# A change to a kernel

A Trainium2 kernel in raw Bass. Each change is traced through the code before it is run; then its result is given, and at the end why.

## The inputs

From the reference program:

~~~python
kernel_name = 'mk_sandwich_d2_jaxref_r8_a6b464'
~~~

The reference program's inputs, by name, type and shape:

~~~text
L0_attn_x: float32 [8, 256, 256]
L0_attn_Wq: float32 [256, 256]
L0_attn_Wk: float32 [256, 256]
L0_attn_Wv: float32 [256, 256]
L0_attn_Wo: float32 [256, 256]
L0_ffn_Wr: float32 [64, 256]
L0_ffn_router_bias: float32 [64]
L0_ffn_affinity: float32 [64, 4]
L0_ffn_te_W1: float32 [128, 256]
L0_ffn_te_b1: float32 [128]
L0_ffn_te_W2: float32 [4, 128]
L0_ffn_te_b2: float32 [4]
L0_ffn_Wg: float32 [64, 256, 64]
L0_ffn_Wu: float32 [64, 256, 64]
L0_ffn_Wd: float32 [64, 64, 256]
L0_ffn_Sg: float32 [2, 256, 256]
L0_ffn_Su: float32 [2, 256, 256]
L0_ffn_Sd: float32 [2, 256, 256]
L1_attn_Wq: float32 [128, 256]
L1_attn_Wk: float32 [128, 256]
L1_attn_Wv: float32 [256, 256]
L1_attn_Wog: float32 [256, 256]
L1_attn_Wig: float32 [8, 256]
L1_attn_big: float32 [8]
L1_attn_Wfg: float32 [8, 256]
L1_attn_bfg: float32 [8]
L1_attn_gamma: float32 [8, 32]
L1_attn_Wout: float32 [256, 256]
L1_ffn_w_gate: float32 [256, 1024]
L1_ffn_w_up: float32 [256, 1024]
L1_ffn_w_down: float32 [1024, 256]
~~~

## The kernel

This version passes the check below. Parts that the changes do not touch are left out, as marked.

~~~python
from contextlib import ExitStack
import numpy as np
import concourse.bass as bass
from concourse import mybir
ALU = mybir.AluOpType
ACT = mybir.ActivationFunctionType
AXX = mybir.AxisListType.X
F32 = mybir.dt.float32
F32R = mybir.dt.float32r
BF16 = mybir.dt.bfloat16
U32 = mybir.dt.uint32
P = 128
NB, T, D = 8, 256, 256
NT = NB * T // P
KC = D // P
NPASS = 2
NU = 2
NUNIT = NPASS * NU
H0, HD0 = 16, 16
H1, QK1, DV1 = 8, 16, 32
E, FE, TOPK, ND = 64, 64, 4, 4
NPAIR = E // 2
NSH = 4
NJ = NPAIR + NSH
RING = 4
BW = 2 * KC * P + D
NI = 8
STEPS = NUNIT * NI
CAP = 15.0
NEG = -3.0e38
LN_EPS, HEAD_EPS = 1e-5, 1e-6
class Chain:
    def __init__(self, eng, sem, base=0):
        self.eng, self.sem, self.base, self.n = eng, sem, base, 0
    def __call__(self, ins):
        self.n += 1
        ins.then_inc(self.sem, 1)
        self.eng.wait_ge(self.sem, self.base + self.n)
def build(nc, io, out):
    ctx = ExitStack()
    with ctx:
        def sb(name, shape, dt=F32):
            return ctx.enter_context(nc.sbuf_tensor(name, shape, dt))
        def sem(name):
            return ctx.enter_context(nc.semaphore(name))
        S = [ctx.enter_context(nc.psum_tensor(f"S{i}", [P, 512], F32)) for i in range(4)]
        T0 = ctx.enter_context(nc.psum_tensor("T0", [P, 512], F32))
        T1 = ctx.enter_context(nc.psum_tensor("T1", [P, 512], F32))
        Z = ctx.enter_context(nc.psum_tensor("Z", [P, 512], F32))
        O = ctx.enter_context(nc.psum_tensor("O", [P, 512], F32))
        TB = [T0, T1]
# ... lines 52 to 54 left out
        identb = sb("identb", [P, P], BF16)
        mask_ts = sb("mask_ts", [P, P], BF16)
# ... lines 57 to 69 left out
            def view(shape, dt=F32):
                n = int(np.prod(shape[1:]))
                words = n if dt in (F32, U32) else (n + 1) // 2
                v = arena[0:shape[0], at[0]:at[0] + words]
                at[0] += words
                assert at[0] * 4 <= nbytes, (name, at[0] * 4)
                if dt != F32:
                    v = v.bitcast(dt)
                if len(shape) == 3:
                    v = v.rearrange("p (a b) -> p a b", b=shape[2])
                if len(shape) == 4:
                    v = v.rearrange("p (a b c) -> p a b c", b=shape[2], c=shape[3])
                return v
            def rewind():
                at[0] = 0
            return view, rewind
        view, rewind = views("attn_w", 24 * 1024)
# ... lines 87 to 102 left out
        bfg15 = view([H1, 1])
        raw = sb("raw", [P, RING, BW])
        parts = sb("parts", [P, NI * 2 * BW + 4096], F32R)
        wpart = parts[:, 0:4 * BW].rearrange("p (a k w) -> p a k w", a=2, k=2)
        selE = parts[:, 4 * BW:4 * BW + E * FE].rearrange("p (e f) -> p e f", e=E)
        hp = parts[:, NI * 2 * BW:NI * 2 * BW + 2048].rearrange("p (m k t) -> p m k t", m=2, k=2)
        cpart = parts[:, NI * 2 * BW + 2048:]
        words = [0]
        def in_parts(n):
            words[0] += 2 * KC * n
            return parts[:, words[0] - 2 * KC * n:words[0]].rearrange("p (k c w) -> p k c w", k=2, c=KC)
        wq_p, wk_p, wv_p, wo_p, xn_p, z_p = (in_parts(n) for n in (512, 512, D, D, T, T))
        lastw = parts[:, 0:NI * 2 * BW].rearrange("p (n k w) -> p n k w", n=NI, k=2)
        hsp = parts[:, NI * 2 * BW:].rearrange("p (k j t) -> p k j t", k=2, j=4)
        te1 = sb("te1", [P, KC, P])
        te_b1 = sb("te_b1", [P, 1])
        te2 = sb("te2", [P, ND])
        te_b2 = sb("te_b2", [NB, ND])
        aff = sb("aff", [ND, E])
        rbias = sb("rbias", [P, E])
        lg_all = sb("lg_all", [P, NT, E])
        xmT = sb("xmT", [P, KC, NB])
        view, rewind = views("work", 42 * 1024)
        xn = view([P, 2, D])
        xnT = view([P, KC, T])
        tmp = view([P, 2, D])
        qT = view([P, 4, T])
        kT = view([P, 4, T])
        vpad = view([P, 2, H0, 2 * HD0])
        prob = [view([P, 2, 384]) for _ in range(3)]
        probT = [view([P, 2, 384]) for _ in range(2)]
        negmax = view([P, 2, H0])
        rowsum = view([P, 2, H0])
        xn2 = view([P, 2, D])
        xn2T = view([P, KC, T])
        rewind()
        tdx = view([ND, NB, P])
        eye2 = view([P, E])
        lg = view([P, NT, E])
        rsel = view([P, NT, E])
# ... lines 143 to 153 left out
        hf = [view([P, 512]) for _ in range(2)]
        tmp2 = view([P, 2, D])
        hb = view([P, 4, 512])
        ab = view([P, 4, 512])
        c1 = view([P, 1, 512], BF16)
        c2 = view([P, 2, 512], BF16)
        c3 = view([P, 3, 512], BF16)
        tallies = [view([P, 512], BF16) for _ in range(2)]
        rewind()
        view([P, 2, D])
        view([P, KC, T])
        view([P, 2, D])
        q1 = view([P, 2, T])
        k1 = view([P, 2, T])
        v1 = view([P, 2, H1, DV1 + 1])
        eo = view([P, 2, D])
        gi = view([H1, T])
        gf = view([H1, T])
        gls = view([H1, T])
        gF = view([H1, T])
        gm = view([H1, T])
        gAf = view([H1, T])
        gG = view([H1, T])
        ones1 = view([H1, T])
        gcol = view([P, 2, H1])
        em = view([P, 2, H1])
# ... lines 180 to 205 left out
        def hold(eng, name):
            eng.sem_inc(s[name], 1)
        def halves(bank):
            return bank[:].rearrange("p (a b) -> p a b", b=T)
        def bc(ap, shape):
            return ap.to_broadcast(shape)
# ... lines 212 to 224 left out
            def blocks(source, n, load):
                for j in range(n):
                    if not (isinstance(load, int) and load + j < RING):
                        sp.wait_ge(s["f_wl"], load + j - RING + 1)
                    sp.dma_start(raw[:, j % RING, :], source[j]).then_inc(s[f"w_raw{j % RING}"], 16)
# ... lines 230 to 241 left out
        def _(pool):
# ... lines 243 to 262 left out
            def ln_event(event, cp):
                pool.wait_ge(s["ln_mv"], event + 1)
                hold(pool, "turn_p")
                cp(pool.tensor_scalar(veps[:], mv[:, :, 1], LN_EPS, None, ALU.add))
                pool.tensor_tensor(rstd[:], veps[:], mhalf[:, 0:2], ALU.pow).then_inc(s["ln_rs"], 1)
# ... lines 268 to 282 left out
            def head_event(b, cp):
                pool.wait_ge(s["c_hv"], b + 1)
                hold(pool, "turn_p")
                cp(pool.tensor_scalar(hv, hv, 1.0 / DV1, HEAD_EPS, ALU.mult, ALU.add))
                pool.tensor_tensor(hv, hv, mhalf[:], ALU.pow).then_inc(s["c_hr"], 1)
# ... lines 288 to 304 left out
            for i in range(STEPS + 4):
                u, n = divmod(i, NI)
                if i >= 4:
                    k = i - 4
                    pool.wait_ge(s["d_hh"], k + 1)
                    pool.tensor_tensor(hsp[:, 1, k % 4, :], hb[:, k % 4, :], hsp[:, 0, k % 4, :],
                                       ALU.subtract).then_inc(s["d_hl"], 1)
                if i < STEPS and u and n in (5, 6):
                    ln_event(base + 2 * (u - 1) + n - 5, cp)
            for k in range(2):
                ln_event(base + 2 * (NUNIT - 1) + k, cp)
        @block.scalar
        def _(act):
            def input_copy(b):
                act.wait_ge(s["a_xt"], b + 1)
                act.activation(xn_p[:, 0], halves(O), ACT.Copy).then_inc(s["a_xtc"], 1)
            def query_copies(b, groups):
                for g in groups:
                    act.wait_ge(s["a_qk"], b * 4 + g + 1)
                    act.activation(qT[:, g, :], S[g][:, 0:T], ACT.Copy, scale=0.25).then_inc(s["a_q"], 1)
            def exponentials(b, u):
                act.wait_ge(s["a_mx"], b * 8 + u + 1)
                if u >= 3:
                    act.wait_ge(s["a_pt"], b * 8 + u - 2)
                for r in range(2):
                    h = 2 * u + r
                    bank = S[2 * (u % 2) + r]
                    act.activation(prob[u % 3][:, r, 0:128], bank[:, 0:128], ACT.Exp, bias=negmax[:, 0, h:h + 1],
                                   accum_out=rowsum[:, 0, h:h + 1])
                    last = act.activation(prob[u % 3][:, r, 128:384], bank[:, 128:384], ACT.Exp,
                                          bias=negmax[:, 1, h:h + 1], accum_out=rowsum[:, 1, h:h + 1])
                last.then_inc(s["a_exp"], 1)
            def next_input_copies(b):
                act.wait_ge(s["a_x2t"], b + 1)
                act.activation(xn2T, halves(O), ACT.Copy).then_inc(s["a_x2c"], 1)
                act.activation(xr[:, 0, :, bass.ds(b * T, T)], halves(O), ACT.Copy).then_inc(s["a_xall"], 1)
            def attention(b, first, last):
                for u in range(8):
                    exponentials(b, u)
                    if u == 4 and not first:
                        next_input_copies(b - 1)
                    if u == 6 and not last:
                        input_copy(b + 1)
                if not last:
                    query_copies(b + 1, range(4))
                act.wait_ge(s["a_pv"], b * 8 + 8)
                act.activation(z_p[:, 0], halves(Z), ACT.Copy).then_inc(s["a_ztc"], 1)
            act.wait_ge(s["w_a"], 80)
            for w, wp in ((wq0, wq_p), (wk0, wk_p), (wv0, wv_p), (wo0, wo_p)):
                act.activation(wp[:, 0], w, ACT.Copy).then_inc(s["a_wh"], 1)
            input_copy(0)
            query_copies(0, range(4))
# ... lines 357 to 362 left out
            act.wait_ge(s["w_te"], 96)
            act.activation(h1T[:], S[0][:, 0:NB], ACT.Gelu, bias=te_b1[:, 0:1], scale=1.0 / T).then_inc(s["t_h1c"], 1)
            act.wait_ge(s["t_sub"], 1)
            act.activation(td[:], tl[:], ACT.Exp).then_inc(s["t_exp"], 1)
            act.wait_ge(s["r_sub"], 1)
            act.activation(comb, lg, ACT.Exp).then_inc(s["r_exp"], 1)
            def high_weights(load, j):
                act.wait_ge(s[f"w_raw{j % RING}"], 16 * ((load + j) // RING + 1))
                if load + j >= 2:
                    act.wait_ge(s["f_blk"], load + j - 1)
                act.activation(wpart[:, j % 2, 0, :], raw[:, j % RING, :], ACT.Copy).then_inc(s["f_wh"], 1)
            def experts(p):
                for n in range(NU * NJ):
                    j, m = n // NU, n % NU
                    act.wait_ge(s["f_g"], p * NU * NJ + n + 1)
                    if p * NU * NJ + n >= 2:
                        act.wait_ge(s["f_h"], p * NU * NJ + n - 1)
                    act.activation(sgl[m], S[m][:], ACT.Silu).then_inc(s["f_sg"], 1)
                    act.wait_ge(s["f_h"], p * NU * NJ + n + 1)
                    act.activation(hp[:, m, 0, :], hf[m], ACT.Copy).then_inc(s["f_hh"], 1)
                    if m == 0 and p * NJ + j + 1 < NPASS * NJ:
                        high_weights(0, p * NJ + j + 1)
            high_weights(0, 0)
            for p in range(NPASS):
                experts(p)
                act.wait_ge(s["f_blk"], (p + 1) * NJ)
                for k, bank in enumerate((T0, T1, Z, O)):
                    if p:
                        act.wait_ge(s["f_added"], (p - 1) * 4 + k + 1)
                    act.activation(rows_sb[k], bank[:], ACT.Copy).then_inc(s["f_rows"], 1)
            def input_copy1(b):
                act.wait_ge(s["c_xt"], b + 1)
                act.activation(xnT, halves(T0), ACT.Copy).then_inc(s["c_xtc"], 1)
            def gate_functions(b):
                act.wait_ge(s["c_gt"], b + 1)
                act.activation(gi, T1[0:H1, 0:T], ACT.Tanh, bias=big15, scale=1.0 / CAP)
                act.activation(gf, T1[32:32 + H1, 0:T], ACT.Tanh, bias=bfg15, scale=1.0 / CAP).then_inc(s["c_tanh"], 1)
                act.wait_ge(s["c_tanh"], b + 1)
                act.activation(gf, gf, ACT.Exp, scale=-CAP).then_inc(s["c_ef"], 1)
                act.wait_ge(s["c_ef"], b + 1)
                act.activation(gls, gf, ACT.Ln, bias=1.0).then_inc(s["c_ls"], 1)
            def query_copies1(b):
                for g in range(2):
                    act.wait_ge(s["c_qk"], b * 2 + g + 1)
                    act.activation(q1[:, g, :], S[g][:, 0:T], ACT.Copy, scale=0.25).then_inc(s["c_q"], 1)
            def output_gate(b):
                act.wait_ge(s["c_vog"], b + 1)
                act.activation(eo, halves(S[3]), ACT.Exp, scale=-1.0).then_inc(s["c_eo"], 1)
                act.wait_ge(s["c_gcol"], b + 1)
                act.activation(em, T1[:, 16:32].rearrange("p (a b) -> p a b", b=H1), ACT.Exp,
                               scale=-1.0).then_inc(s["c_em"], 1)
            def final_input_copy(b):
                act.wait_ge(s["c_x4t"], b + 1)
                act.activation(xr[:, 0, :, bass.ds(b * T, T)], halves(T0), ACT.Copy).then_inc(s["c_xhi"], 1)
            def last_high_weights(n):
                act.wait_ge(s["w_ffn"], 16 * (n // RING + 1))
                act.activation(lastw[:, n, 0, :], raw[:, n % RING, :], ACT.Copy).then_inc(s["f_wh"], 1)
            def mlstm(b, first, last):
                for h in range(H1):
# ... lines 422 to 436 left out
                act.wait_ge(s["c_hoT"], b + 1)
                act.activation(hT, halves(T0), ACT.Copy).then_inc(s["c_hoTc"], 1)
                if not last:
                    output_gate(b + 1)
# ... lines 441 to 449 left out
            def silu(i):
                act.wait_ge(s["d_g"], i + 1)
                if i >= 2:
                    act.wait_ge(s["d_h"], i - 1)
                act.activation(sgl[i % 2], S[i % 2][:], ACT.Silu).then_inc(s["d_sg"], 1)
            def magnitudes(i):
                act.wait_ge(s["d_h"], i + 1)
                if i % 4 == 0 and i:
                    act.wait_ge(s["d_cmp"], i // 4)
                act.activation(ab[:, i % 4, :], hb[:, i % 4, :], ACT.Abs).then_inc(s["d_abs"], 1)
            def high_hidden(i):
                act.wait_ge(s["d_hs"], i + 1)
                if i >= 4:
                    act.wait_ge(s["d_dn"], i - 3)
                act.activation(hsp[:, 0, i % 4, :], hb[:, i % 4, :], ACT.Copy).then_inc(s["d_hh"], 1)
            silu(0)
            for i in range(STEPS + 3):
# ... lines 467 to 475 left out
        def _(pe):
            def transposes(src, bank):
                for t in range(2):
                    for c in range(KC):
                        last = pe.transpose(bank[:, c * T + t * P:c * T + (t + 1) * P], src[:, t, c * P:(c + 1) * P],
                                            ident[:])
                return last
            def project(dst, lhs, rhs, t):
                for c in range(KC):
                    last = pe.matmul(dst, lhs[:, c, t * P:(t + 1) * P], rhs[:, c, :], start=(c == 0), stop=(c == KC - 1))
                return last
# ... lines 487 to 490 left out
            def input_transposes(b):
                pe.wait_ge(s["a_xn"], b + 1)
                transposes(xn, O).then_inc(s["a_xt"], 1)
            def three(dst, a, b, start, stop):
                pe.matmul(dst, a(0), b(0), start=start, stop=False, skip_group_check=True)
                pe.matmul(dst, a(0), b(1), start=False, stop=False, skip_group_check=True)
                return pe.matmul(dst, a(1), b(0), start=False, stop=stop, skip_group_check=True)
            def project_parts(dst, lhs, rhs, t):
                for c in range(KC):
                    last = three(dst, lambda k: lhs[:, k, c, t * P:(t + 1) * P], lambda k: rhs[:, k, c, :],
                                 c == 0, c == KC - 1)
                return last
            def project_qk(b, g):
                if g == 0:
                    pe.wait_ge(s["a_xtl"], b + 1)
                for w, o in ((wq_p, 0), (wk_p, T)):
                    for c in range(KC):
                        last = three(S[g][:, o:o + T], lambda k: w[:, k, c, g * P:(g + 1) * P],
                                     lambda k: xn_p[:, k, c, :], c == 0, c == KC - 1)
                last.then_inc(s["a_qk"], 1)
            def project_v(b):
                for t in range(2):
                    last = project_parts(O[:, t * D:(t + 1) * D], xn_p, wv_p, t)
                last.then_inc(s["a_vps"], 1)
            def scores(b, u):
                if u >= 2:
                    pe.wait_ge(s["a_exp"], b * 8 + u - 1)
                for r in range(2):
                    h = 2 * u + r
                    g, p0 = h // 4, 32 * (h % 4)
                    bank = S[2 * (u % 2) + r]
                    q, k = qT[p0:p0 + HD0, g, :], kT[p0:p0 + HD0, g, :]
                    pe.matmul(bank[:, 0:128], q[:, 0:128], k[:, 0:128], start=True, stop=False)
                    pe.matmul(bank[:, 0:128], identb[:], mask_ts[:], start=False, stop=True)
                    pe.matmul(bank[:, 128:384], q[:, 128:256], k, start=True, stop=True)
                    last = pe.matmul(bank[:, 256:384], identb[:], mask_ts[:], start=False, stop=True,
                                     skip_group_check=True)
                last.then_inc(s["a_sc"], 1)
            def prob_transposes(b, u, first):
                pe.wait_ge(s["a_norm"], b * 8 + u + 1)
                if u >= 1:
                    pe.wait_ge(s["a_ptc"], b * 8 + u)
                elif not first:
                    pe.wait_ge(s["a_yr"], b)
                for r in range(2):
                    for c in range(3):
                        last = pe.transpose(TB[r][:, c * P:(c + 1) * P], prob[u % 3][:, r, c * P:(c + 1) * P],
                                            ident[:])
                last.then_inc(s["a_pt"], 1)
            def values(b, u):
                pe.wait_ge(s["a_ptc"], b * 8 + u + 1)
                p0, o = 32 * (u % 4), (u // 4) * T
                for r in range(2):
                    h, pt = 2 * u + r, probT[u % 2][:, r, :]
                    pe.matmul(Z[p0:p0 + 32, o:o + T], vpad[:, 0, h, :], pt[:, 0:256], start=(r == 0), stop=True,
                              skip_group_check=True)
                    last = pe.matmul(Z[p0:p0 + 32, o + 128:o + T], vpad[:, 1, h, :], pt[:, 256:384], start=False,
                                     stop=True, skip_group_check=True)
                last.then_inc(s["a_pv"], 1)
            def next_input_transposes(b):
                pe.wait_ge(s["a_xn2"], b + 1)
                transposes(xn2, O).then_inc(s["a_x2t"], 1)
            def router_logits(b):
                pe.wait_ge(s["a_xall"], b + 2)
                for t in range(2):
                    last = project(O[:, t * E:(t + 1) * E], xn2T, wr, t)
                last.then_inc(s["a_lg"], 1)
            def attention(b, first, last):
                pe.wait_ge(s["a_q"], b * 4 + 4)
                pe.wait_ge(s["a_k"], b * 4 + 4)
                for u in range(11):
                    if u < 8:
                        scores(b, u)
                    if u == 0:
                        pe.wait_ge(s["a_v"], b + 1)
                    if 2 <= u <= 9:
                        prob_transposes(b, u - 2, first)
                    if u == 4 and not first:
                        next_input_transposes(b - 1)
                    if u == 6 and not first:
                        router_logits(b - 1)
                    if u == 7 and not last:
                        if not first:
                            pe.wait_ge(s["a_lgc"], b)
                        input_transposes(b + 1)
                    if u >= 3:
                        values(b, u - 3)
                    if u == 8 and not last:
                        pe.wait_ge(s["a_exp"], b * 8 + 7)
                        project_qk(b + 1, 0)
                        project_qk(b + 1, 1)
                    if u == 9 and not last:
                        pe.wait_ge(s["a_exp"], b * 8 + 8)
                        project_qk(b + 1, 2)
                        project_qk(b + 1, 3)
                if not last:
                    project_v(b + 1)
                pe.wait_ge(s["a_ztl"], b + 1)
                for t in range(2):
                    last_mm = project_parts(T1[:, t * D:(t + 1) * D], z_p, wo_p, t)
                last_mm.then_inc(s["a_y"], 1)
# ... lines 592 to 622 left out
            ROWS = (T0, T1, Z, O)
            def gate_up(bank, which, w, tok):
                for c in range(KC):
                    o = (which * KC + c) * P
                    last = three(bank[:], lambda k: w[:, k, o:o + P], lambda k: xr[:, k, c, tok],
                                 c == 0, c == KC - 1)
                return last
            def rows_down(m, h, w, first, final):
                for t in range(4):
                    bank, o = ROWS[2 * m + t // 2], (t % 2) * D
                    last = three(bank[:, o:o + D], lambda k: h(k)[:, t * P:(t + 1) * P], w,
                                 first and t % 2 == 0, final)
                return last
# ... lines 636 to 652 left out
                def down_unit(n):
                    j, m = n // NU, n % NU
                    pe.wait_ge(s["f_hl"], p * NU * NJ + n + 1)
                    if p and j == 0:
                        pe.wait_ge(s["f_rows"], (p - 1) * 4 + 2 * m + 2)
                    last = rows_down(m, lambda k: hp[:, m, k, :], lambda k: wpart[:, j % 2, k, 2 * KC * P:BW],
                                     j == 0, j == NJ - 1)
                    if m == NU - 1:
                        last.then_inc(s["f_blk"], 1)
# ... lines 662 to 668 left out
            def input_transposes1(b):
                pe.wait_ge(s["c_xn"], b + 1)
                transposes(xn, T0).then_inc(s["c_xt"], 1)
            def gates(b):
                pe.wait_ge(s["c_xtc"], b + 1)
                for c in range(KC):
                    last = pe.matmul(T1[0:32 + H1, 0:T], wgates[:, c, :], xnT[:, c, :], start=(c == 0),
                                     stop=(c == KC - 1))
                last.then_inc(s["c_gt"], 1)
            def projections(b):
                for g in range(2):
                    for w, o in ((wq1, 0), (wk1, T)):
                        for c in range(KC):
                            last = pe.matmul(S[g][:, o:o + T], w[:, c, g * P:(g + 1) * P], xnT[:, c, :],
                                             start=(c == 0), stop=(c == KC - 1))
                    last.then_inc(s["c_qk"], 1)
                for t in range(2):
                    project(S[2][:, t * D:(t + 1) * D], xnT, wv1, t)
                    last = project(S[3][:, t * D:(t + 1) * D], xnT, wog1, t)
                last.then_inc(s["c_vog"], 1)
            def gate_columns(b):
                pe.wait_ge(s["c_gates"], b + 1)
                hold(pe, "turn_t")
                for i, src in enumerate((gG, gm)):
                    for t in range(2):
                        o = (2 * i + t) * H1
                        last = pe.transpose(T1[:, o:o + H1], src[:, t * P:(t + 1) * P], ident[0:H1, 0:H1])
                last.then_inc(s["c_gT"], 1)
            def scores1(b, h):
                if h >= 2:
                    pe.wait_ge(s["c_w"], b * H1 + h - 1)
                g, p0 = h // 4, 32 * (h % 4)
                q, k = q1[p0:p0 + QK1, g, :], k1[p0:p0 + QK1, g, :]
                sc, dc = S[h % 2], S[2 + h % 2]
                pe.matmul(sc[:, 0:256], k[:, 0:128], q, start=True, stop=True)
                pe.matmul(sc[:, 256:384], k[:, 128:256], q[:, 128:256], start=True, stop=True)
                for o, t0 in ((0, 0), (256, 128)):
                    pe.matmul(dc[:, o:o + 256 - t0], sel1[:, h, :], gA[:, t0:256], start=True, stop=True)
                    last = pe.matmul(dc[:, o:o + 128], identb[:], mask_st[:], start=False, stop=True,
                                     skip_group_check=True)
                last.then_inc(s["c_sd"], 1)
            def values1(b, h):
                pe.wait_ge(s["c_w"], b * H1 + h + 1)
                o = h * (DV1 + 1)
                w = wt[h % 2]
                pe.matmul(Z[:, o:o + 33], w[:, 0:128], v1[:, 0, h, :], start=True, stop=True)
                pe.matmul(O[:, o:o + 33], w[:, 128:256], v1[:, 0, h, :], start=True, stop=False)
                return pe.matmul(O[:, o:o + 33], w[:, 256:384], v1[:, 1, h, :], start=False, stop=True)
            def final_input_transposes(b):
                pe.wait_ge(s["c_xn4"], b + 1)
                transposes(xn4, T0).then_inc(s["c_x4t"], 1)
            def hidden(i):
                u, n = divmod(i, NI)
                if i >= 2:
                    pe.wait_ge(s["d_sg"], i - 1)
                tok = slice(u * 512, (u + 1) * 512)
                gate_up(S[i % 2], 0, lastw[:, n], tok).then_inc(s["d_g"], 1)
                if i >= 2:
                    pe.wait_ge(s["d_h"], i - 1)
                gate_up(S[2 + i % 2], 1, lastw[:, n], tok).then_inc(s["d_u"], 1)
            def mlstm(b, first, last):
                pe.wait_ge(s["c_q"], b * 2 + 2)
                pe.wait_ge(s["c_k"], b * 2 + 2)
                pe.wait_ge(s["c_v"], b + 1)
                pe.wait_ge(s["c_em"], b + 1)
# ... lines 734 to 750 left out
                else:
                    pe.wait_ge(s["f_wl"], NPASS * NJ + NI)
                    pe.wait_ge(s["c_xall"], 3)
                    hidden(0)
# ... lines 755 to 771 left out
            def down2(i):
                u, n = divmod(i, NI)
                pe.wait_ge(s["d_hl"], i + 1)
                if n == 0 and u >= 2:
                    pe.wait_ge(s["d_x"], u - 1)
                rows_down(u % 2, lambda k: hsp[:, k, n % 4, :], lambda k: lastw[:, n, k, 2 * KC * P:BW],
                          n == 0, n == NI - 1).then_inc(s["d_dn"], 1)
            for i in range(STEPS + 5):
                if 2 <= i < STEPS:
# ... lines 781 to 784 left out
        def _(dve):
            def ln_stats(srcs, event, ch):
                ln_moments(srcs, ch)
                dve.wait_ge(s["ln_rs"], event + 1)
            def ln_moments(srcs, ch):
                hold(dve, "turn_v")
                for t, src in enumerate(srcs):
                    last = dve.bn_stats(st[:, t, :], src)
                ch(last)
                hold(dve, "turn_v")
                for t in range(2):
                    last = dve.bn_aggr(mv[:, t, :], st[:, t, :])
                last.then_inc(s["ln_mv"], 1)
            def ln_apply(dsts, srcs):
                for t, (dst, src) in enumerate(zip(dsts, srcs)):
                    last = dve.tensor_scalar(dst, src, mv[:, t, 0:1], rstd[:, t:t + 1], ALU.subtract, ALU.mult)
                return last
            def tile(i):
                return x_sb[:, bass.ds(i, 1), :].squeeze(1)
            dve.wait_ge(s["x_in"], 16)
            def input_stats(b, ch):
                ln_moments([tile(2 * b + t) for t in range(2)], ch)
            def input_norm(b):
                dve.wait_ge(s["ln_rs"], event(b) + 1)
                ln_apply([xn[:, t, :] for t in range(2)], [tile(2 * b + t) for t in range(2)]).then_inc(s["a_xn"], 1)
            def input_low(b):
                dve.wait_ge(s["a_xtc"], b + 1)
                dve.tensor_tensor(xn_p[:, 1], halves(O), xn_p[:, 0], ALU.subtract).then_inc(s["a_xtl"], 1)
            def output_low(b):
                dve.wait_ge(s["a_ztc"], b + 1)
                dve.tensor_tensor(z_p[:, 1], halves(Z), z_p[:, 0], ALU.subtract).then_inc(s["a_ztl"], 1)
            def key_copies(b):
                for g in range(4):
                    dve.wait_ge(s["a_q"], b * 4 + g + 1)
                    dve.tensor_copy(kT[:, g, :], S[g][:, T:2 * T]).then_inc(s["a_k"], 1)
            def value_copy(b):
                dve.wait_ge(s["a_vps"], b + 1)
                for r in range(2):
                    last = dve.tensor_copy(
                        vpad[:, :, r::2, r * HD0:(r + 1) * HD0].rearrange("p t h e -> p (t h) e"),
                        O[:].rearrange("p (t h r e) -> p (t h) r e", t=2, r=2, e=HD0)[:, :, r, :])
                last.then_inc(s["a_v"], 1)
            def maxima(b, u):
                dve.wait_ge(s["a_sc"], b * 8 + u + 1)
                for r in range(2):
                    h = 2 * u + r
                    bank = S[2 * (u % 2) + r]
                    dve.tensor_reduce(negmax[:, 0, h:h + 1], bank[:, 0:128], AXX, ALU.max, negate=True)
                    last = dve.tensor_reduce(negmax[:, 1, h:h + 1], bank[:, 128:384], AXX, ALU.max, negate=True)
                last.then_inc(s["a_mx"], 1)
            def normalise(b, u, ch):
                dve.wait_ge(s["a_exp"], b * 8 + u + 1)
                sums = rowsum[:, :, 2 * u:2 * u + 2]
                ch(dve.reciprocal(sums, sums))
                for r in range(2):
                    h, pr = 2 * u + r, prob[u % 3][:, r, :]
                    dve.tensor_scalar(pr[:, 0:128], pr[:, 0:128], rowsum[:, 0, h:h + 1], None, ALU.mult)
                    last = dve.tensor_scalar(pr[:, 128:384], pr[:, 128:384], rowsum[:, 1, h:h + 1], None, ALU.mult)
                last.then_inc(s["a_norm"], 1)
            def copies(b, u):
                dve.wait_ge(s["a_pt"], b * 8 + u + 1)
                for r in range(2):
                    last = dve.tensor_copy(probT[u % 2][:, r, :], TB[r][:, 0:384])
                last.then_inc(s["a_ptc"], 1)
            def output_stats(b, ch):
                dve.wait_ge(s["a_y"], b + 1)
                ln_moments([T1[:, t * D:(t + 1) * D] for t in range(2)], ch)
            def output_norm(b, ch):
                dve.wait_ge(s["ln_rs"], post_event(b) + 1)
                ch(ln_apply([tmp[:, t, :] for t in range(2)], [T1[:, t * D:(t + 1) * D] for t in range(2)]))
                dve.sem_inc(s["a_yr"], 1)
            def residual(b, ch):
                both = x_sb[:, bass.ds(2 * b, 2), :]
                ch(dve.tensor_tensor(both, both, tmp, ALU.add))
                ln_moments([tile(2 * b + t) for t in range(2)], ch)
            def next_input_norm(b):
                dve.wait_ge(s["ln_rs"], post_event(b) + 2)
                ln_apply([xn2[:, t, :] for t in range(2)], [tile(2 * b + t) for t in range(2)]).then_inc(s["a_xn2"], 1)
            def next_input_low(b):
                dve.wait_ge(s["a_x2c"], b + 1)
                dve.tensor_reduce(xmT[:, :, bass.ds(b, 1)], xn2T, AXX, ALU.add).then_inc(s["a_xm"], 1)
                dve.wait_ge(s["a_xall"], b + 2)
                dve.tensor_tensor(xr[:, 1, :, bass.ds(b * T, T)], xn2T, xr[:, 0, :, bass.ds(b * T, T)],
                                  ALU.subtract).then_inc(s["a_xlo"], 1)
            def router_copy(b):
                dve.wait_ge(s["a_lg"], b + 1)
                dve.tensor_copy(lg_all[:, bass.ds(2 * b, 2), :],
                                O[:, 0:2 * E].rearrange("p (t e) -> p t e", e=E)).then_inc(s["a_lgc"], 1)
            def event(b):
                return b if isinstance(b, int) and b == 0 else 3 * b - 2
            def post_event(b):
                return 3 * b + (1 if isinstance(b, int) and b == NB - 1 else 2)
            def attention(b, first, last):
                ch = Chain(dve, s["cha"], A_LINKS(b))
                for u in range(11):
                    if u == 0 and not first:
                        output_stats(b - 1, ch)
                    if u == 7 and not first:
                        router_copy(b - 1)
                    if u < 8:
                        maxima(b, u)
                    if u == 1 and not first:
                        output_norm(b - 1, ch)
                    if 1 <= u <= 8:
                        normalise(b, u - 1, ch)
                    if u == 2 and not first:
                        residual(b - 1, ch)
                    if u == 3 and not first:
                        next_input_norm(b - 1)
                    if u == 5 and not last:
                        input_stats(b + 1, ch)
                    if u == 6 and not last:
                        input_norm(b + 1)
                    if u == 6 and not first:
                        next_input_low(b - 1)
                    if 2 <= u <= 9:
                        copies(b, u - 2)
                    if u == 7 and not last:
                        input_low(b + 1)
                if not last:
                    key_copies(b + 1)
                    value_copy(b + 1)
                output_low(b)
                return ch.n
# ... lines 909 to 912 left out
            for i, (w, wp) in enumerate(((wq0, wq_p), (wk0, wk_p), (wv0, wv_p), (wo0, wo_p))):
                dve.wait_ge(s["a_wh"], i + 1)
                dve.tensor_tensor(wp[:, 1], w, wp[:, 0], ALU.subtract).then_inc(s["a_wl"], 1)
            input_low(0)
            key_copies(0)
            dve.wait_ge(s["const_done"], 1)
            value_copy(0)
            def A_LINKS(b):
                return 0 if isinstance(b, int) and b == 0 else 9 + (b - 1) * 13
# ... lines 922 to 940 left out
            ch(dve.reciprocal(tm[:], tm[:]))
            dve.tensor_scalar(td[:], td[:], tm[:, 0:1], None, ALU.mult).then_inc(s["t_td"], 1)
            dve.wait_ge(s["t_tT"], 1)
            dve.tensor_copy(tdx, bc(S[2][0:ND, 0:NB].unsqueeze(2), [ND, NB, P])).then_inc(s["t_tx"], 1)
# ... lines 945 to 958 left out
            ch(dve.tensor_copy(topf, topi))
            dve.tensor_tensor(lg, lg, bc(rmx.unsqueeze(2), [P, NT, E]), ALU.subtract).then_inc(s["r_sub"], 1)
            iob = bc(iota[:].unsqueeze(1), [P, NT, E])
            for k in range(TOPK):
# ... lines 963 to 971 left out
            ch(dve.reciprocal(rS, rS))
            dve.tensor_tensor(comb, comb, bc(rS.unsqueeze(2), [P, NT, E]), ALU.mult).then_inc(s["r_comb"], 1)
            dve.wait_ge(s["sel_done"], 1)
            dve.tensor_copy(selE[:], bc(eye2.unsqueeze(2), [P, E, FE]))
# ... lines 976 to 981 left out
            def rows_stats(p, k, ch):
                dve.wait_ge(s["f_rows"], 4 * p + k + 1)
                ln_moments([rows_sb[k][:, t * D:(t + 1) * D] for t in range(2)], ch)
            def rows_add(p, k, event, scratch, ch):
                dve.wait_ge(s["ln_rs"], event + 1)
                ch(ln_apply([scratch[:, t, :] for t in range(2)], [rows_sb[k][:, t * D:(t + 1) * D] for t in range(2)]))
                rows = x_sb[:, 8 * p + 2 * k:8 * p + 2 * k + 2, :]
                ch(dve.tensor_tensor(rows, rows, scratch, ALU.add))
                dve.sem_inc(s["f_added"], 1)
            def low_weights(load, j):
                dve.wait_ge(s["f_wh"], load + j + 1)
                dve.tensor_tensor(wpart[:, j % 2, 1, :], raw[:, j % RING, :], wpart[:, j % 2, 0, :],
                                  ALU.subtract).then_inc(s["f_wl"], 1)
            ch = Chain(dve, s["chb"])
            low_weights(0, 0)
            for p in range(NPASS):
                for n in range(NU * NJ):
# ... lines 999 to 1004 left out
                    dve.wait_ge(s["f_u"], i + 1)
                    dve.tensor_tensor(hf[m], sgl[m], S[2][:], ALU.mult).then_inc(s["f_h"], 1)
                    dve.wait_ge(s["f_hh"], i + 1)
                    dve.tensor_tensor(hp[:, m, 1, :], hf[m], hp[:, m, 0, :], ALU.subtract).then_inc(s["f_hl"], 1)
                    if m == 0 and p * NJ + j + 1 < NPASS * NJ:
                        low_weights(0, p * NJ + j + 1)
# ... lines 1011 to 1022 left out
            def input_stats1(b, ch):
                ln_moments([tile(2 * b + t) for t in range(2)], ch)
            def input_norm1(b):
                dve.wait_ge(s["ln_rs"], base + (event(b) if not isinstance(b, int) or b else -4) + 1)
                ln_apply([xn[:, t, :] for t in range(2)], [tile(2 * b + t) for t in range(2)]).then_inc(s["c_xn"], 1)
            def scans(b, ch):
                dve.wait_ge(s["c_ls"], b + 1)
                dve.tensor_scalar(gi, gi, CAP, None, ALU.mult)
                ch(dve.tensor_scalar(gls, gls, -1.0, None, ALU.mult))
                dve.tensor_tensor_scan(gF, ones1, gls, 0.0, ALU.mult, ALU.add)
                ch(dve.tensor_tensor_scan(gm, gls, gi, 0.0, ALU.add, ALU.max))
            def gate_rows(b, ch):
                ch(dve.tensor_tensor(gAf, gF, gm, ALU.subtract))
                ch(dve.tensor_copy(gA[0:H1, :], gAf))
                dve.tensor_tensor(gA[32:32 + H1, :], gAf, gA[0:H1, :], ALU.subtract)
                dve.tensor_tensor(gG, gi, gF, ALU.subtract).then_inc(s["c_gates"], 1)
            def gate_columns(b):
                dve.wait_ge(s["c_gT"], b + 1)
                dve.tensor_copy(gcol, T1[:, 0:16].rearrange("p (a b) -> p a b", b=H1)).then_inc(s["c_gcol"], 1)
            def key_value_copies(b):
                for g in range(2):
                    dve.wait_ge(s["c_q"], b * 2 + g + 1)
                    dve.tensor_copy(k1[:, g, :], S[g][:, T:2 * T]).then_inc(s["c_k"], 1)
                dve.wait_ge(s["c_vog"], b + 1)
                dve.tensor_copy(v1[:, :, :, 0:DV1].rearrange("p t h e -> p (t h) e"),
                                S[2][:].rearrange("p (h e) -> p h e", e=DV1)).then_inc(s["c_v"], 1)
            def output_gate(b, t, ch):
                if t == 0:
                    dve.wait_ge(s["c_eo"], b + 1)
                    ch(dve.tensor_scalar(eo, eo, 1.0, None, ALU.add))
                ch(dve.reciprocal(eo[:, t, :], eo[:, t, :]))
                if t:
                    ch(dve.tensor_tensor(eo, eo, bc(gam.unsqueeze(1), [P, 2, D]), ALU.mult))
            def output_stats1(b, ch):
                dve.wait_ge(s["c_y"], b + 1)
                ln_moments([T0[:, t * D:(t + 1) * D] for t in range(2)], ch)
            def output_norm1(b, ch):
                dve.wait_ge(s["ln_rs"], base + post_event(b) + 1)
                ch(ln_apply([tmp[:, t, :] for t in range(2)], [T0[:, t * D:(t + 1) * D] for t in range(2)]))
            def residual1(b, ch):
                res = x_sb[:, bass.ds(2 * b, 2), :]
                ch(dve.tensor_tensor(res, res, tmp, ALU.add))
                ln_moments([tile(2 * b + t) for t in range(2)], ch)
            def final_input_norm(b):
                dve.wait_ge(s["ln_rs"], base + post_event(b) + 2)
                ln_apply([xn4[:, t, :] for t in range(2)], [tile(2 * b + t) for t in range(2)]).then_inc(s["c_xn4"], 1)
            def final_input_low(b):
                dve.wait_ge(s["c_xhi"], b + 1)
                dve.tensor_tensor(xr[:, 1, :, bass.ds(b * T, T)], halves(T0), xr[:, 0, :, bass.ds(b * T, T)],
                                  ALU.subtract).then_inc(s["c_xall"], 1)
            def weights1(b, h):
                dve.wait_ge(s["c_dec"], b * H1 + h + 1)
                dve.tensor_tensor(wt[h % 2], dec[h % 2], S[h % 2][:, 0:384], ALU.mult).then_inc(s["c_w"], 1)
            def last_low_weights(n):
                dve.wait_ge(s["f_wh"], NPASS * NJ + n + 1)
                dve.tensor_tensor(lastw[:, n, 1, :], raw[:, n % RING, :], lastw[:, n, 0, :],
                                  ALU.subtract).then_inc(s["f_wl"], 1)
            def mlstm(b, ch, first, last):
                for h in range(H1):
# ... lines 1082 to 1130 left out
                dve.wait_ge(s["c_hr"], b + 1)
                dve.tensor_tensor(hnf, hcf, bc(hv.unsqueeze(2), [P, 16, DV1]), ALU.mult).then_inc(s["c_ho"], 1)
                if not last:
                    gate_columns(b + 1)
# ... lines 1135 to 1159 left out
            def product(i):
                dve.wait_ge(s["d_sg"], i + 1)
                dve.wait_ge(s["d_u"], i + 1)
                if i >= 4:
                    dve.wait_ge(s["d_hl"], i - 3)
                dve.tensor_tensor(hb[:, i % 4, :], sgl[i % 2], S[2 + i % 2][:], ALU.mult).then_inc(s["d_h"], 1)
            def compare(dst, j, i):
                dve.wait_ge(s["d_abs"], i - i % 4 + j + 1)
                return dve.tensor_tensor(dst, ab[:, 0:j, :], bc(ab[:, j:j + 1, :], [P, j, 512]), ALU.is_ge)
# ... lines 1169 to 1173 left out
            def sparsify(i):
                (a, b_, op), (c, op2), keep, least = rules[i % 4]
                tally = tallies[i % 2]
                if i >= 2:
                    dve.wait_ge(s["d_hs"], i - 1)
                ch(dve.tensor_tensor(tally, a, b_, op))
                ch(dve.tensor_tensor(tally, tally, c, op2))
                dve.scalar_tensor_tensor(hb[:, i % 4, :], tally, least, hb[:, i % 4, :],
                                         keep, ALU.mult).then_inc(s["d_hs"], 1)
            ROWS = (T0, T1, Z, O)
            def unit_stats(u, k):
                if k == 0:
                    dve.wait_ge(s["d_dn"], NI * (u + 1))
                bank = ROWS[2 * (u % 2) + k]
                ln_moments([bank[:, t * D:(t + 1) * D] for t in range(2)], ch)
            def unit_residual(u, k):
                bank, rows = ROWS[2 * (u % 2) + k], x_sb[:, 4 * u + 2 * k:4 * u + 2 * k + 2, :]
                dve.wait_ge(s["ln_rs"], base + 2 * u + k + 1)
                ch(ln_apply([tmp2[:, t, :] for t in range(2)], [bank[:, t * D:(t + 1) * D] for t in range(2)]))
                ch(dve.tensor_tensor(rows, rows, tmp2, ALU.add))
                if k:
                    dve.sem_inc(s["d_x"], 1)
# ... lines 1196 to 1224 left out
    def kmajor(w):
        return np.ascontiguousarray(w.reshape(KC, P, -1).transpose(1, 0, 2))
    def heads(w, n, k):
        wt = np.zeros((D, n, 32), w.dtype)
        wt[:, :, :k] = w.T.reshape(D, n, k)
        return kmajor(wt.reshape(D, n * 32))
    def blocks(g, u, d):
        n = g.shape[1] // P
        gu = [w.reshape(KC, P, n, P).transpose(2, 1, 0, 3).reshape(n, P, KC * P) for w in (g, u)]
        return np.concatenate(gu + [d.reshape(n, P, D)], axis=2)
# ... lines 1235 to 1256 left out
def kernel(**inputs):
    import concourse.bacc as bacc
    from concourse.bass_utils import run_bass_kernel_spmd
    nc = bacc.Bacc("TRN2", target_bir_lowering=False, num_devices=1)
    arrays, io = {}, {}
    for name, v in _laid_out({k: np.asarray(v) for k, v in inputs.items()}).items():
        arrays[f"in_{name}"] = np.ascontiguousarray(v)
        io[name] = nc.dram_tensor(f"in_{name}", v.shape, mybir.dt.from_np(v.dtype), kind="ExternalInput").ap()
    out = nc.dram_tensor("out", (NB * T, D), F32, kind="ExternalOutput").ap()
    build(nc, io, out)
    r = run_bass_kernel_spmd(nc, [arrays], core_ids=[0])
    return r.results[0]["out"].reshape(NB, T, D)
~~~

## The check

Each version is built for the chip and then run in the instruction-level simulator with its race detector on. The run must end, and the outputs must be finite and agree with the reference within bounds. A version can fail by a data race, a semaphore race, a deadlock, NaN or inf, wrong values, a read of memory that it has not written, or a refusal by the build. The simulator fills memory that was never written with NaN and refuses most reads of bytes that still belong to an earlier tile.

## Change 1, to the kernel above

~~~diff
--- before.py
+++ after.py
@@ -112,6 +112,10 @@
             words[0] += 2 * KC * n
             return parts[:, words[0] - 2 * KC * n:words[0]].rearrange("p (k c w) -> p k c w", k=2, c=KC)
         wq_p, wk_p, wv_p, wo_p, xn_p, z_p = (in_parts(n) for n in (512, 512, D, D, T, T))
+        qk_at = parts[:, NI * 2 * BW - 4096:]
+        q0, k0 = (qk_at[:, i * 2048:(i + 1) * 2048].rearrange("p (k g t) -> p k g t", k=2, g=4) for i in range(2))
+        q1, k1 = (qk_at[:, 4096 + i * 1024:4096 + (i + 1) * 1024].rearrange("p (k g t) -> p k g t", k=2, g=2)
+                  for i in range(2))
         lastw = parts[:, 0:NI * 2 * BW].rearrange("p (n k w) -> p n k w", n=NI, k=2)
         hsp = parts[:, NI * 2 * BW:].rearrange("p (k j t) -> p k j t", k=2, j=4)
         te1 = sb("te1", [P, KC, P])
@@ -126,8 +130,6 @@
         xn = view([P, 2, D])
         xnT = view([P, KC, T])
         tmp = view([P, 2, D])
-        qT = view([P, 4, T])
-        kT = view([P, 4, T])
         vpad = view([P, 2, H0, 2 * HD0])
         prob = [view([P, 2, 384]) for _ in range(3)]
         probT = [view([P, 2, 384]) for _ in range(2)]
@@ -163,8 +165,6 @@
         view([P, 2, D])
         view([P, KC, T])
         view([P, 2, D])
-        q1 = view([P, 2, T])
-        k1 = view([P, 2, T])
         v1 = view([P, 2, H1, DV1 + 1])
         eo = view([P, 2, D])
         gi = view([H1, T])
@@ -321,7 +321,8 @@
             def query_copies(b, groups):
                 for g in groups:
                     act.wait_ge(s["a_qk"], b * 4 + g + 1)
-                    act.activation(qT[:, g, :], S[g][:, 0:T], ACT.Copy, scale=0.25).then_inc(s["a_q"], 1)
+                    act.activation(q0[:, 0, g, :], S[g][:, 0:T], ACT.Copy, scale=0.25)
+                    act.activation(k0[:, 0, g, :], S[g][:, T:2 * T], ACT.Copy).then_inc(s["a_q"], 1)
             def exponentials(b, u):
                 act.wait_ge(s["a_mx"], b * 8 + u + 1)
                 if u >= 3:
@@ -404,7 +405,8 @@
             def query_copies1(b):
                 for g in range(2):
                     act.wait_ge(s["c_qk"], b * 2 + g + 1)
-                    act.activation(q1[:, g, :], S[g][:, 0:T], ACT.Copy, scale=0.25).then_inc(s["c_q"], 1)
+                    act.activation(q1[:, 0, g, :], S[g][:, 0:T], ACT.Copy, scale=0.25)
+                    act.activation(k1[:, 0, g, :], S[g][:, T:2 * T], ACT.Copy).then_inc(s["c_q"], 1)
             def output_gate(b):
                 act.wait_ge(s["c_vog"], b + 1)
                 act.activation(eo, halves(S[3]), ACT.Exp, scale=-1.0).then_inc(s["c_eo"], 1)
@@ -519,10 +521,10 @@
                     h = 2 * u + r
                     g, p0 = h // 4, 32 * (h % 4)
                     bank = S[2 * (u % 2) + r]
-                    q, k = qT[p0:p0 + HD0, g, :], kT[p0:p0 + HD0, g, :]
-                    pe.matmul(bank[:, 0:128], q[:, 0:128], k[:, 0:128], start=True, stop=False)
-                    pe.matmul(bank[:, 0:128], identb[:], mask_ts[:], start=False, stop=True)
-                    pe.matmul(bank[:, 128:384], q[:, 128:256], k, start=True, stop=True)
+                    q, k = q0[p0:p0 + HD0, :, g, :], k0[p0:p0 + HD0, :, g, :]
+                    three(bank[:, 0:128], lambda i: q[:, i, 0:128], lambda i: k[:, i, 0:128], True, True)
+                    pe.matmul(bank[:, 0:128], identb[:], mask_ts[:], start=False, stop=True, skip_group_check=True)
+                    three(bank[:, 128:384], lambda i: q[:, i, 128:256], lambda i: k[:, i, :], True, True)
                     last = pe.matmul(bank[:, 256:384], identb[:], mask_ts[:], start=False, stop=True,
                                      skip_group_check=True)
                 last.then_inc(s["a_sc"], 1)
@@ -556,10 +558,10 @@
                     last = project(O[:, t * E:(t + 1) * E], xn2T, wr, t)
                 last.then_inc(s["a_lg"], 1)
             def attention(b, first, last):
-                pe.wait_ge(s["a_q"], b * 4 + 4)
-                pe.wait_ge(s["a_k"], b * 4 + 4)
                 for u in range(11):
                     if u < 8:
+                        if u < 2:
+                            pe.wait_ge(s["a_k"], b * 4 + 2 * u + 2)
                         scores(b, u)
                     if u == 0:
                         pe.wait_ge(s["a_v"], b + 1)
@@ -698,10 +700,10 @@
                 if h >= 2:
                     pe.wait_ge(s["c_w"], b * H1 + h - 1)
                 g, p0 = h // 4, 32 * (h % 4)
-                q, k = q1[p0:p0 + QK1, g, :], k1[p0:p0 + QK1, g, :]
+                q, k = q1[p0:p0 + QK1, :, g, :], k1[p0:p0 + QK1, :, g, :]
                 sc, dc = S[h % 2], S[2 + h % 2]
-                pe.matmul(sc[:, 0:256], k[:, 0:128], q, start=True, stop=True)
-                pe.matmul(sc[:, 256:384], k[:, 128:256], q[:, 128:256], start=True, stop=True)
+                three(sc[:, 0:256], lambda i: k[:, i, 0:128], lambda i: q[:, i, :], True, True)
+                three(sc[:, 256:384], lambda i: k[:, i, 128:256], lambda i: q[:, i, 128:256], True, True)
                 for o, t0 in ((0, 0), (256, 128)):
                     pe.matmul(dc[:, o:o + 256 - t0], sel1[:, h, :], gA[:, t0:256], start=True, stop=True)
                     last = pe.matmul(dc[:, o:o + 128], identb[:], mask_st[:], start=False, stop=True,
@@ -816,7 +818,8 @@
             def key_copies(b):
                 for g in range(4):
                     dve.wait_ge(s["a_q"], b * 4 + g + 1)
-                    dve.tensor_copy(kT[:, g, :], S[g][:, T:2 * T]).then_inc(s["a_k"], 1)
+                    dve.scalar_tensor_tensor(q0[:, 1, g, :], S[g][:, 0:T], 0.25, q0[:, 0, g, :], ALU.mult, ALU.subtract)
+                    dve.tensor_tensor(k0[:, 1, g, :], S[g][:, T:2 * T], k0[:, 0, g, :], ALU.subtract).then_inc(s["a_k"], 1)
             def value_copy(b):
                 dve.wait_ge(s["a_vps"], b + 1)
                 for r in range(2):
@@ -1042,7 +1045,8 @@
             def key_value_copies(b):
                 for g in range(2):
                     dve.wait_ge(s["c_q"], b * 2 + g + 1)
-                    dve.tensor_copy(k1[:, g, :], S[g][:, T:2 * T]).then_inc(s["c_k"], 1)
+                    dve.scalar_tensor_tensor(q1[:, 1, g, :], S[g][:, 0:T], 0.25, q1[:, 0, g, :], ALU.mult, ALU.subtract)
+                    dve.tensor_tensor(k1[:, 1, g, :], S[g][:, T:2 * T], k1[:, 0, g, :], ALU.subtract).then_inc(s["c_k"], 1)
                 dve.wait_ge(s["c_vog"], b + 1)
                 dve.tensor_copy(v1[:, :, :, 0:DV1].rearrange("p t h e -> p (t h) e"),
                                 S[2][:].rearrange("p (h e) -> p h e", e=DV1)).then_inc(s["c_v"], 1)
~~~

### Trace

1. Hunks in order.
- Declarations: `qk_at` is a new view of `parts`, with `q0, k0` ([P,2,4,T]) and `q1, k1` ([P,2,2,T]).
- "work" arena: `qT, kT` leave the attention layout and the old `q1, k1` leave the mLSTM layout, so later views move down.
- ACT `query_copies` and `query_copies1`: a second copy (the key) goes before the `a_q`/`c_q` increment.
- PE `scores`: `three` on high/low parts. PE `attention`: the waits `a_q`, `a_k` >= b*4+4 become `a_k` >= b*4+2u+2 for u<2.
- PE `scores1`: `three` into `sc`.
- DVE `key_copies` and `key_value_copies`: two subtractions per group, low parts in F32R.

2. Where do the new views lie? BW = 512+256 = 768 and NI*2*BW = 12288, so `parts` has 16384 words. `in_parts` gives wq_p 0-2048, wk_p 2048-4096, wv_p 4096-5120, wo_p 5120-6144, xn_p 6144-7168, z_p 7168-8192. `qk_at` starts at 12288-4096 = 8192. q0 is 8192-10240 and k0 is 10240-12288, each 2*4*256 = 2048 words. q1 is 12288-13312 and k1 is 13312-14336, each 2*2*256 = 1024. Nothing from the attention phase is overlapped and every index is in bounds.

3. Does a later tenant collide with q0/k0? `wpart` is 0-3072 and `selE` 3072-7168, both below 8192. `lastw` is 0-12288 and covers q0/k0 from n=5 upward, but it is filled in the mLSTM phase, after the expert matmuls, which PE issues after all attention scores. `cpart` starts at 14336. No live overlap with q0/k0.

4. Does q1/k1 collide with `hp` (12288-14336) or `hsp` (12288-16384)? The first q1 write waits `c_qk` >= 1, incremented by a PE matmul of `projections`. The Trainium skill states that matmuls start and complete in program order, so the expert `rows_down` reads of `hp` precede it, assuming the printed phase order holds. ACT and DVE wrote `hp` earlier, and PE waited on `f_hl` before reading it. At the other end, `high_hidden(0)` writes `hsp` after `d_hs`, which comes from `d_h`, from `d_u`, from PE `hidden(0)`. `hidden(0)` reuses S[0] and S[2], score and decay banks, and stands in the tail of the last `mlstm`. `lastw` ends exactly at 12288, so the weight loads under mLSTM do not touch q1. Ordered.

5. ACT and DVE on the S banks. For b=0, g=0, ACT waits `a_qk` >= 1, copies S[0][:,0:256] to q0 and S[0][:,256:512] to k0, and the second copy increments `a_q` to 1. The skill gives ScalarE as a strict FIFO, so the first copy is covered too. DVE waits `a_q` >= 1 before both of its reads of S[0], so the two engines never read one bank together. For g=3, `a_q` = 4, then DVE, then `a_k` = 4. For b=7 the values are 29 to 32. The counts per block stay 4 and 4. In mLSTM, `c_q` and `c_k` stay at 2 per block.

6. Is the weaker PE wait enough? At u=0 of b=0, `a_k` >= 2: groups 0 and 1 are copied, and `scores(0,0)` writes only S[0], S[1] and reads g = 0. ACT and DVE may still be on S[2], S[3] and columns g=2,3 of q0/k0, which are other banks and other bytes. At u=1, `a_k` >= 4 frees S[2], S[3]. For b=3 the waits are 14 and 16; for b=7, 30 and 32. The removed `a_q` wait is implied, since DVE waits on `a_q` before each `a_k` increment. `a_v` >= b+1 follows `scores(b,0)`, and its DVE increment lies after all four key copies. Each wait has an earlier producer, so no cycle appears.

7. Overwriting q0/k0 for b+1: ACT writes after `a_qk`, incremented by `project_qk(b+1,g)` at u=8 or 9, after `scores(b,7)` on PE. DVE's low parts come after `a_q`. The old reads are complete.

8. PSUM accumulation. `three(bank[:,0:128], ..., True, True)` clears the bits with its first matmul and adds the next two; the mask adds onto set bits. The second `three` clears the bank's bits, not its data, so 0:128 keeps its finished values. Its three products cover 128:384 and set those bits, and the mask then adds at 256:384. In `scores1` the two regions of `sc` are likewise completed in turn. The order of start flags is sound.

9. Operands. `scalar_tensor_tensor(q0[:,1,g], S[g], 0.25, q0[:,0,g], mult, subtract)` has one PSUM input, within the skill's limit, and its argument order matches the call in `sparsify`. It gives 0.25*S - high. The `tensor_tensor` also has one PSUM input. Both matmul operands are F32R, written as F32R by ACT and DVE. Starts at partitions 0, 32, 64, 96 with 16 rows are as before. Both parts are written before `a_k`, so no operand is unwritten. hi*hi + hi*lo + lo*hi drops only lo*lo. The skill does not give fp32r limits for short K; nothing printed forbids it.

10. Shifted arena. In attention, vpad moves from 3584 to 1536, and xn2/xn2T from 8512/9024 to 6464/6976. Second-layout writers such as `tdx` and `lg` come after PE has read the last xn2T: `lg` work needs the router logits, and silus need PE matmuls issued later. In mLSTM, v1 moves from 2560 to 1536-2064 and eo, gi and the rest follow 1024 words lower. Could the ones column of v1, or `ones1`, now land on a live expert buffer, or `hb` on a live xn4? Lines 143-153, 180-205 and the ones writers are left out (a further rewind must lie in 143-153, since the listed sizes exceed 10752 words otherwise). No printed line shows a collision; this stays as residual risk.

11. Weighing: no printed line yields a fault. The riskiest new access is q1/k1 sharing bytes with `hp` and `hsp`. It is closed by `act.wait_ge(s["c_qk"], b * 2 + g + 1)` on entry and by the `d_u` → `d_h` → `d_hs` chain on exit. Should the forecast be wrong, the likeliest cause is a race through the shifted arena in unseen lines. The expected result is a pass.

Verdict before the run: it passes the check (chance of passing: 77 in 100).

### Result

The version passed the check.

## Why change 1 passed

A near version failed with a data race:

~~~text
PsumBankConflict: PSUM bank conflict (core 0): PE WRITE(S1) and the earlier Activation READ(S1) both use PSUM bank 1, partitions 0-31, and nothing orders them: the earlier instruction is Activation instruction #9 and engine PE is only synchronized with Activation instructions through #7.
Prior Instruction I-524 : ACT Activation out=[dt.float32r@parts_set+10496:[[16384, 128], [1, 256]]] in=[dt.float32@S1_set+256:[[512, 128], [1, 256]], 0, 1, 0] func=ActivationFunctionType.Copy  update:S[a_q]++1
[cut]
~~~

From that version to this one:

~~~diff
--- before.py
+++ after.py
@@ -561,6 +561,6 @@
                 for u in range(11):
                     if u < 8:
-                        if u % 2 == 0:
-                            pe.wait_ge(s["a_k"], b * 4 + u // 2 + 1)
+                        if u < 2:
+                            pe.wait_ge(s["a_k"], b * 4 + 2 * u + 2)
                         scores(b, u)
                     if u == 0:
~~~

The easiest place to break is the narrowed wait before the first scores of each batch. `scores(b, 0)` reads only group 0 of `q0` and `k0`. It writes two banks, because `bank = S[2 * (u % 2) + r]` gives S[0] and S[1]. S[1] also holds the projections of group 1, which ACT and DVE are still copying out.

`pe.wait_ge(s["a_k"], b * 4 + 2 * u + 2)` asks for 2 at b=0, u=0, so both banks are drained. At u=1 it asks for 4, so S[2] and S[3] are too. Each `a_k` increment follows a DVE wait on `a_q`, which covers ACT's copies of that group.

The near version asked for `b * 4 + u // 2 + 1`, which is 1 at u=0. Its message names ACT's read of `S1_set+256` into `parts_set+10496`. That is `k0[:, 0, 1, :]`: 10240 + 256. ACT #9 is this copy, counting four weight copies, one input copy and two copies per group. Synchronization through #7 is group 0 alone.

The deciding rule comes from the message and agrees with the Trainium skill's page on PSUM: accesses by two engines to one bank and quadrant must be ordered, whatever the columns. At u=1 the near version had no wait of its own, but the earlier `pe.wait_ge(s["a_v"], b + 1)` already covers all four groups.

The trace in hindsight. Step 6 decided it: it matched `a_k` >= 2 to S[0] and S[1], and `a_k` >= 4 to S[2] and S[3]. Recounted, the waits 14 and 16 for b=3, and 30 and 32 for b=7, hold. So do the word ranges in steps 2 and 3 and the shifts in step 10. 

Steps 3, 4 and 10 rest partly on left-out lines: when `lastw` is filled, where `hidden(0)` stands in the last `mlstm`, and who writes the ones. The simulator pass settles step 10's doubt about the shifted arena for the checker. Behaviour on a chip, including fp32r with 16 contraction rows, is not run.

To carry over. When a wait for all projection copies is split per score step, count the groups whose PSUM banks the next matmuls overwrite, as well as the group they read.
